# A change to a kernel

A Trainium2 kernel in raw Bass. Each change is traced through the code before it is run; then its result is given, and at the end why.

## The inputs

The reference program's inputs, by name, type and shape:

~~~text
x: float32 [16, 112, 256]
ctx_768: float32 [16, 375, 192]
L0_xattn_Wq1: float32 [256, 1024]
L0_xattn_Wk1: float32 [256, 1024]
L0_xattn_Wv1: float32 [256, 1024]
L0_xattn_Wo1: float32 [1024, 256]
L0_xattn_bo1: float32 [256]
L0_xattn_Wq2: float32 [256, 1024]
L0_xattn_Wk2: float32 [192, 1024]
L0_xattn_Wv2: float32 [192, 1024]
L0_xattn_Wo2: float32 [1024, 256]
L0_xattn_bo2: float32 [256]
L0_xattn_Wp: float32 [256, 2048]
L0_xattn_bp: float32 [2048]
L0_xattn_Wf: float32 [1024, 256]
L0_xattn_bf: float32 [256]
L0_xattn_g1: float32 [256]
L0_xattn_b1: float32 [256]
L0_xattn_g2: float32 [256]
L0_xattn_b2: float32 [256]
L0_xattn_g3: float32 [256]
L0_xattn_b3: float32 [256]
L1_xattn_Wq: float32 [256, 256]
L1_xattn_bq: float32 [256]
L1_xattn_Wk: float32 [192, 256]
L1_xattn_bk: float32 [256]
L1_xattn_Wv: float32 [192, 256]
L1_xattn_bv: float32 [256]
L1_xattn_Wo: float32 [256, 256]
L1_xattn_bo: float32 [256]
L1_xattn_ln_g: float32 [256]
L1_xattn_ln_b: float32 [256]
L1_xattn_W1: float32 [256, 1024]
L1_xattn_b1: float32 [1024]
L1_xattn_W2: float32 [1024, 256]
L1_xattn_b2: float32 [256]
~~~

## The kernel

This version passes the check below. Parts that the changes do not touch are left out, as marked.

~~~python
from contextlib import ExitStack
import concourse.bass as bass
from concourse import mybir
F32 = mybir.dt.float32
F32R = mybir.dt.float32r
ALU = mybir.AluOpType
ACT = mybir.ActivationFunctionType
AX = mybir.AxisListType
B, N, D = 16, 112, 256
S, C = 375, 192
H = 16
NP = H // 2
DH = 64
INNER = H * DH
DL = D // H
FF = 4 * D
KT = D // 128
ST = 126
NS = 3
SP = NS * ST
CR = C - 128
GB = 4
NG = B // GB
GT = GB * N
EPS = 1e-5
LAG = 3
PS = 4
def f32(ap):
    return ap.bitcast(F32)
# ... lines 30 to 32 left out
    sb = lambda name, shape, dt=F32: ctx.enter_context(nc.sbuf_tensor(name, shape, dt))
    k.x = sb("x_tokens", [N, 1 + B + GB, D])
    k.ident = sb("ident", [128, 128])
    k.stage = sb("w_stage", [128, 3, 2048])
    k.ctx_raw = sb("ctx", [ST, NS, C])
    k.vrows = sb("vector_rows", [NCOL, 128])
    k.consts = sb("vector_columns", [128, NCOL])
    k.bcast = sb("bias_rows", [N, 3, D])
    k.half = sb("minus_half", [N, GB])
    k.eps = sb("eps", [N, GB])
    k.ones = sb("ones", [128, 1])
    k.psum = ctx.enter_context(nc.psum_tensor("banks", [128, 8, 512], F32))
    k.bank = [k.psum[:, i, :] for i in range(8)]
    k.sem = lambda name: ctx.enter_context(nc.semaphore(name))
# ... lines 47 to 79 left out
    def __init__(self, nc, sb, sem, p, src, gain, shift, norm=True):
# ... lines 81 to 85 left out
        self.xh = sb(p + "ln_out", [N, GB, D])
        self.yf = sb(p + "xT", [128, KT, GT])
        self.hi = sb(p + "xT_hi", [128, KT, GT], F32R)
        self.lo = sb(p + "xT_lo", [128, KT, GT], F32R)
# ... lines 90 to 94 left out
        self.norm_done = sem(p + "ln_norm_done")
        self.turned = sem(p + "ln_turned")
        self.full_done = sem(p + "ln_full_done")
        self.hi_done = sem(p + "ln_hi_done")
        self.lo_done = sem(p + "ln_lo_done")
# ... lines 100 to 128 left out
    def pe_turn(self, nc, pe, k, g, banks):
        for b in range(GB):
            pe.wait_ge(self.norm_done, g * GB + b + 1)
            for t in range(KT):
                nc.tensor.transpose(banks[t][:, b * N:(b + 1) * N], self.xh[:, b, t * 128:(t + 1) * 128],
                                    k.ident[0:N, 0:N]).then_inc(self.turned, 1)
# ... lines 135 to 163 left out
def mm3(nc, out, wh, wl, xh, xl, kt, last=True):
    for t in range(kt):
        nc.tensor.matmul(out, wh(t), xh(t), start=(t == 0), stop=False)
        nc.tensor.matmul(out, wh(t), xl(t), start=False, stop=False)
        ins = nc.tensor.matmul(out, wl(t), xh(t), start=False, stop=(t == kt - 1))
    return ins
def self_attention(nc, k, a, nxt):
    with ExitStack() as ctx:
        sb = lambda name, shape, dt=F32: ctx.enter_context(nc.sbuf_tensor("A_" + name, shape, dt))
        sem = phase_semaphores(k, 0)
        wh = [sb(f"w{w}_hi", [128, KT, INNER], F32R) for w in "qkv"]
        wl = [sb(f"w{w}_lo", [128, KT, INNER], F32R) for w in "qkv"]
        wo = sb("wo", [128, NP, D])
        gb_rows = sb("gain_shift_rows", [2 * KT, 128])
        first_gb = sb("gain_shift", [128, 2 * KT])
        ln = LN(nc, sb, sem, "", k.x, first_gb[:, 0:KT], first_gb[:, KT:2 * KT])
# ... lines 180 to 184 left out
        oT = sb("oT", [128, NP, N])
        nm = sb("neg_max", [N, 2, 2, 4])
        sm = sb("sums", [N, 2, 2, 4])
        rc = sb("rsums", [N, 2, 2, 4])
        tmp = sb("attn_out", [N, D])
        SB, TB = k.psum[:, 0:4, :], k.bank[4:6]
        OB, YB = k.bank[6], k.bank[7]
        wo_in, w_hi, w_lo, wv_lo = sem("wo_in"), sem("w_hi"), sem("w_lo"), sem("wv_lo")
        gb_in, gb_turned, gb_set = sem("gain_shift_in"), sem("gain_shift_turned"), sem("gain_shift_set")
        init = sem("init")
        qk_mm, q_out, k_out = sem("qk_mm"), sem("q_out"), sem("k_out")
        v_mm, v_act, v_dve = sem("v_mm"), sem("v_act"), sem("v_dve")
        s_done, max_done, exp_done = sem("scores_done"), sem("max_done"), sem("exp_done")
        rcp_done, norm_done, t_done = sem("rcp_done"), sem("norm_done"), sem("turned")
        pt_act, pt_dve, av_done, o_out = sem("probsT_act"), sem("probsT_dve"), sem("av_done"), sem("oT_out")
        y_done, y_out, x_done = sem("y_done"), sem("y_out"), sem("x_done")
        STEPS = 2 * GB
        EXP0, PT0, O0, Y0, X0 = 16, 1, 1, 1, 1
# ... lines 203 to 263 left out
            def queries(g, u):
                act.wait_ge(qk_mm, g * 2 * NP + 2 * u + 1)
                nc.scalar.activation(q[:, u, :], SB[:, 0, 0:GT], ACT.Copy, scale=DH ** -0.5).then_inc(q_out, 1)
# ... lines 267 to 272 left out
            def pt_evac(i):
                act.wait_ge(t_done, 2 * i + 1)
                nc.scalar.activation(PT[:, 0, :, :].rearrange("p u n -> p (u n)"), TB[0][0:N, 0:4 * N], ACT.Copy
                                     ).then_inc(pt_act, 1)
# ... lines 277 to 331 left out
            def keys(g, u):
                dve.wait_ge(qk_mm, g * 2 * NP + 2 * u + 2)
                nc.vector.tensor_copy(kk[:, u, :], SB[:, 1, 0:GT]).then_inc(k_out, 1)
# ... lines 335 to 346 left out
            def pt_evac(i):
                dve.wait_ge(t_done, 2 * i + 2)
                nc.vector.tensor_copy(PT[:, 1, :, :].rearrange("p u n -> p (u n)"), TB[1][0:N, 0:4 * N]
                                      ).then_inc(pt_dve, 1)
# ... lines 351 to 357 left out
            def x_update(t):
                dve.wait_ge(y_out, Y0 + t + 1)
                xt = k.x[:, bass.ds(t, 1), :].rearrange("p a d -> p (a d)")
                nc.vector.tensor_tensor(xt, xt, tmp[:, :], ALU.add).then_inc(x_done, 1)
# ... lines 362 to 428 left out
            def turn(i, par):
                pe.wait_ge(pt_act, i + PT0)
                pe.wait_ge(pt_dve, i + PT0)
                for j in range(2):
                    pe.wait_ge(norm_done, 2 * i + j + 1)
                    for u in range(4):
                        ins = nc.tensor.transpose(TB[j][0:N, u * N:(u + 1) * N], P[:, par, j, u, :], k.ident[0:N, 0:N])
                    ins.then_inc(t_done, 1)
# ... lines 437 to 464 left out
            def new_values(g, n):
                b, c = n // 2, slice(512 * (n % 2), 512 * (n % 2 + 1))
                tok = slice(b * N, (b + 1) * N)
                mm3(nc, (OB, YB)[n % 2][0:N, :], lambda t: ln.hi[:, t, tok], lambda t: ln.lo[:, t, tok],
                    lambda t: wh[2][:, t, c], lambda t: wl[2][:, t, c], KT).then_inc(v_mm, 1)
# ... lines 470 to 529 left out
def mm5(nc, out, lh, rh, turned):
    (w, wl), (c0, c0l, c1) = (rh, lh) if turned else (lh, rh)
    passes = [(w[0], c0), (w[0], c0l), (wl[0], c0), (w[1], c1), (wl[1], c1)]
    for i, (x, y) in enumerate(passes):
        ins = nc.tensor.matmul(out, y if turned else x, x if turned else y, start=(i == 0), stop=(i == 4))
    return ins
# ... lines 536 to 542 left out
        self.T = sb("ctxT", [128, 3, SP], F32R)
        self.loaded = sem("ctx_loaded")
        self.turned = sem("ctx_turned")
        self.hi_done = sem("ctx_hi_done")
        self.lo_done = sem("ctx_lo_done")
# ... lines 548 to 579 left out
def cross_attention(nc, k, a, nxt):
    with ExitStack() as ctx:
        sb = lambda name, shape, dt=F32: ctx.enter_context(nc.sbuf_tensor("B_" + name, shape, dt))
        sem = phase_semaphores(k, 1)
        wqh, wkh, wvh = [sb(f"w{w}_hi", [128, 2, INNER], F32R) for w in "qkv"]
        wql, wkl, wvl = [sb(f"w{w}_lo", [128, 2, INNER], F32R) for w in "qkv"]
        wo = sb("wo", [128, NP, D])
        ln = LN(nc, sb, sem, "", k.x, k.consts[:, 5:7], k.consts[:, 7:9])
# ... lines 588 to 596 left out
        oT = sb("oT", [128, NP, N])
        nm = sb("neg_max", [N, PS, 2])
        sm = sb("sums", [N, PS, 2])
        rc = sb("rsums", [N, PS, 2])
        tmp = sb("attn_out", [N, D])
        SB, TB, OB, YB, PJ = k.bank[0:2], k.bank[2:4], k.bank[4], k.bank[5], k.bank[6:8]
        wo_in, w_hi, w_lo, wv_lo, init = sem("wo_in"), sem("w_hi"), sem("w_lo"), sem("wv_lo"), sem("init")
        q_mm, q_act, q_dve, qh_done, ql_done = sem("q_mm"), sem("q_act"), sem("q_dve"), sem("qh"), sem("ql")
        k_mm, k_hi, k_lo = sem("k_mm"), sem("k_hi_done"), sem("k_lo_done")
        v_mm, v_out = sem("v_mm"), sem("v_out")
        s_done, max_done, exp_done = sem("scores_done"), sem("max_done"), sem("exp_done")
        rcp_done, norm_done, t_done = sem("rcp_done"), sem("norm_done"), sem("turned")
        pt_act, pt_dve, av_done, o_out = sem("probsT_act"), sem("probsT_dve"), sem("av_done"), sem("oT_out")
        y_half, y_done, y_out, x_done = sem("y_half_done"), sem("y_done"), sem("y_out"), sem("x_done")
        EXP0, NORM0, T0, PT0, AV0, O0, Y0 = 2, NP - 1, PS + NP - LAG, 1 + NP - LAG, 2 + NP - LAG - 1, 1 + 1, 1
# ... lines 612 to 652 left out
        def _(act):
# ... lines 654 to 670 left out
            def pt_evac(t, u):
                act.wait_ge(t_done, PS + (t + 1) * NP + u + 1)
                act.wait_ge(av_done, (t + 1) * NP + u + 1)
                nc.scalar.activation(PT[:, u % 2, 0, :, :].rearrange("p s n -> p (s n)"), TB[0][0:ST, 0:NS * N],
                                     ACT.Copy).then_inc(pt_act, 1)
# ... lines 676 to 680 left out
            def keys(t, u, bank):
                act.wait_ge(k_mm, t * NP + u + 1)
                nc.scalar.activation(kh[:, u, :], bank[:, 0:SP], ACT.Copy).then_inc(k_hi, 1)
# ... lines 684 to 716 left out
        def _(dve):
# ... lines 718 to 753 left out
            def pt_evac(t, u):
                dve.wait_ge(t_done, PS + (t + 1) * NP + u + 1)
                dve.wait_ge(av_done, (t + 1) * NP + u + 1)
                nc.vector.tensor_copy(PT[:, u % 2, 1, :, :].rearrange("p s n -> p (s n)"), TB[1][0:ST, 0:NS * N]
                                      ).then_inc(pt_dve, 1)
            def keys(t, u, bank):
                dve.wait_ge(k_hi, t * NP + u + 1)
                nc.vector.tensor_tensor(kl[:, u, :], bank[:, 0:SP], f32(kh[:, u, :]), ALU.subtract).then_inc(k_lo, 1)
            def x_update(t):
                dve.wait_ge(y_done, t + 2)
                dve.wait_ge(x_done, t + 1)
                nc.vector.tensor_tensor(tmp[:, :], YB[0:N, 0:D], k.bcast[:, 1, :], ALU.add).then_inc(y_out, 1)
                dve.wait_ge(y_out, Y0 + t + 2)
                xt = k.x[:, bass.ds(t + 1, 1), :].rearrange("p a d -> p (a d)")
                nc.vector.tensor_tensor(xt, xt, tmp[:, :], ALU.add).then_inc(x_done, 1)
# ... lines 769 to 799 left out
        def _(pe):
# ... lines 801 to 807 left out
            def keys(t, u, bank):
                m = slice(128 * u, 128 * (u + 1))
                mm5(nc, bank[:, 0:SP], ([wkh[:, i, m] for i in range(2)], [wkl[:, i, m] for i in range(2)]),
                    cx.cols(slice(0, SP)), False).then_inc(k_mm, 1)
            def new_values(t, u):
                h, s = u // NS, u % NS
                n = slice(512 * h, 512 * (h + 1))
                mm5(nc, PJ[1][0:ST, :], cx.cols(slice(ST * s, ST * (s + 1))),
                    ([wvh[:, i, n] for i in range(2)], [wvl[:, i, n] for i in range(2)]), True).then_inc(v_mm, 1)
            def scores(t, u):
# ... lines 818 to 827 left out
            def turn(t, u):
# ... lines 829 to 836 left out
            def values(t, u):
# ... lines 838 to 852 left out
            def project(t, part):
# ... lines 854 to 912 left out
def feed_forward(nc, k, a, nxt, p, gated, load_out, wp_raw, wf_raw, wp_name, wf_name, cols, src, gain, shift):
    with ExitStack() as ctx:
        sb = lambda name, shape, dt=F32: ctx.enter_context(nc.sbuf_tensor(p + name, shape, dt))
        sem = phase_semaphores(k, 0)
# ... lines 917 to 921 left out
        ln = LN(nc, sb, sem, "", src, gain, shift)
        hi, lo = [[b, sb("xT_odd" + n, [128, KT, GT], F32R)] for b, n in ((ln.hi, "_hi"), (ln.lo, "_lo"))]
# ... lines 924 to 928 left out
        AB, GBK, YB, TB = k.bank[0:2], k.bank[2:4], k.bank[4:6], k.bank[6:8]
# ... lines 930 to 932 left out
        yT_done, y_turned, x_done = sem("yT_done"), sem("y_turned"), sem("x_done")
# ... lines 934 to 1004 left out
        def _(dve):
# ... lines 1006 to 1031 left out
            with dve.Fori(0, NG // 2) as pair:
                for odd in range(2):
# ... lines 1034 to 1054 left out
                    for i in range(GB // 2):
                        dve.wait_ge(y_turned, g * GB + 2 * i + 2)
                        xt = k.x[:, bass.ds(g * GB + 2 * i + 1, 2), :].rearrange("p a d -> p (a d)")
# ... lines 1058 to 1108 left out
def narrow_attention(nc, k, a, nxt):
    with ExitStack() as ctx:
        sb = lambda name, shape, dt=F32: ctx.enter_context(nc.sbuf_tensor("D_" + name, shape, dt))
        sem = phase_semaphores(k, 1)
        MT, SLOTS = H // 4, 2 * D
        wqh, wql = [sb(f"wq_{n}", [128, 2, SLOTS], F32R) for n in ("hi", "lo")]
        wkh, wkl = [sb(f"wk_{n}", [128, 2, D], F32R) for n in ("hi", "lo")]
        wvh, wvl = [sb(f"wv_{n}", [128, 2, D], F32R) for n in ("hi", "lo")]
        wo = sb("wo", [128, MT, D])
        ln = LN(nc, sb, sem, "", k.x, None, None, norm=False)
        bq, bk = k.consts[:, 45:49], k.consts[:, 49:51]
        ctx_full = sb("ctx_full", [128, 2, SP])
        ctxT = sb("ctxT", [128, 2, 3, SP], F32R)
        qg = sb("q_group", [128, MT, GT])
        qh = sb("q_hi", [128, MT, N], F32R)
        ql = sb("q_lo", [128, MT, N], F32R)
        kf = sb("k_full", [128, SP])
        kh = sb("k_hi", [128, 2, SP], F32R)
        kl = sb("k_lo", [128, 2, SP], F32R)
        v = sb("v", [ST, 2, NS, H, 2, DL])
# ... lines 1129 to 1134 stand in the diff
        sm = sb("sums", [N, 2, H])
        rc = sb("rsums", [N, H])
        rce = sb("rsums_wide", [N, H, 32])
        bqs = sb("bq_scaled", [128, MT])
        SB, TB = k.psum[:, 0:4, :], k.psum[:, 4:6, :]
        OB, PJ = k.bank[6], k.bank[7]
# ... lines 1141 to 1157 stand in the diff
        def _(sp):
            sp.dma_start(bv[:, :, :].rearrange("p h d -> p (h d)"),
                         a["L1_xattn_bv"].rearrange("(o n) -> o n", o=1).to_broadcast([ST, D])).then_inc(bv_in, 16)
            wos = a["L1_xattn_Wo"].rearrange("(c j s d) n -> j d c s n", c=2, j=4, s=2)
            for j in range(4):
                for r in range(2):
                    for c in range(2):
                        at = 32 * j + DL * r
                        sp.dma_start(wo[at:at + DL, 2 * c:2 * c + 2, :], wos[j, :, c, :, :]).then_inc(wo_in, 16)
# ... lines 1167 to 1178 stand in the diff
            for w in (wqh, wql):
                nc.gpsimd.memset(f32(w[:, :, :].rearrange("p t n -> p (t n)")), 0.0).then_inc(wq_zero, 1)
            nc.gpsimd.memset(k.y[:, 1 + B:1 + B + GB, :], 0.0).then_inc(k.ypad_set, 1)
            nc.gpsimd.memset(P[:, :, :, :], 0.0).then_inc(init, 1)
            nc.gpsimd.memset(PT[:, :, :], 0.0).then_inc(init, 1)
            nc.gpsimd.memset(v[:, 1, :, :, 0, :].rearrange("p s h d -> p (s h) d"), 0.0).then_inc(init, 1)
# ... lines 1185 to 1188 left out
            def queries_split(g, t, b, m):
                nc.gpsimd.tensor_tensor(qh[:, m, :], qg[:, m, b * N:(b + 1) * N],
                                        k.ones[:, :].to_broadcast([128, N]), ALU.mult).then_inc(qh_done, 1)
                pool.wait_ge(qh_done, t * MT + m + 1)
                nc.gpsimd.tensor_tensor(ql[:, m, :], qg[:, m, b * N:(b + 1) * N], f32(qh[:, m, :]),
                                        ALU.subtract).then_inc(ql_done, 1)
            def keys_split(n, c):
                pool.wait_ge(k_out, n + 1)
                nc.gpsimd.tensor_tensor(kh[:, c, :], kf[:, :], k.ones[:, :].to_broadcast([128, SP]), ALU.mult
                                        ).then_inc(k_hi, 1)
# ... lines 1199 to 1223 stand in the diff
                    for m in range(MT):
                        if m == 1:
# ... lines 1226 to 1251 stand in the diff
            act.wait_ge(wq_zero, 2)
            for t in range(2):
                to = wqh[:, t, :].rearrange("p (c s j r d) -> p c s j r d", c=2, s=2, j=4, r=2)
                raw = raws["q"][:, t, :].rearrange("p (c j s d) -> p c j s d", c=2, j=4, s=2)
                for s in range(2):
                    nc.scalar.activation(to[:, :, s, :, s, :], raw[:, :, :, s, :], ACT.Copy).then_inc(w_hi, 1)
            act.wait_ge(k.w_in["L1_xattn_Wv"], CONTEXT_LOADS)
            nc.scalar.activation(wvh[:, :, :], raws["v"], ACT.Copy).then_inc(w_hi, 1)
# ... lines 1260 to 1266 stand in the diff
            def exps(i, t, odd, m, half):
                act.wait_ge(max_done, 2 * i + half + 1)
                for j in range(2 * half, 2 * half + 2):
                    nc.scalar.activation(P[:, m % 2, j, 0:S], SB[0:N, j, 0:S], ACT.Exp, bias=nm[:, m % 2, j:j + 1],
                                         accum_out=sm[:, odd, 4 * m + j:4 * m + j + 1]).then_inc(exp_done, 1)
            def keys(n, c):
                act.wait_ge(k_mm, n + 1)
# ... lines 1274 to 1284 stand in the diff
                                     ).then_inc(q_act, 1)
            act.wait_ge(k_mm, 1)
            nc.scalar.activation(kf[:, :], PJ[:, 0:SP], ACT.Identity, bias=bk[:, 0:1]).then_inc(k_out, 1)
# ... lines 1288 to 1337 stand in the diff
                to = wql[:, t, :].rearrange("p (c s j r d) -> p c s j r d", c=2, s=2, j=4, r=2)
                hi = f32(wqh[:, t, :]).rearrange("p (c s j r d) -> p c s j r d", c=2, s=2, j=4, r=2)
                raw = raws["q"][:, t, :].rearrange("p (c j s d) -> p c j s d", c=2, j=4, s=2)
                for s in range(2):
                    nc.vector.tensor_tensor(to[:, :, s, :, s, :], raw[:, :, :, s, :], hi[:, :, s, :, s, :], ALU.subtract
                                            ).then_inc(w_lo, 1)
# ... lines 1344 to 1355 stand in the diff
                dve.wait_ge(t_done, 2 * i + 2)
                nc.vector.tensor_copy(PT[:, 2:4, :], TB[0:ST, :, 0:NS * N]).then_inc(pt_dve, 1)
            def two_values(n, odd, bank):
                dve.wait_ge(v_mm, n)
                nc.vector.tensor_copy(v[:, odd, 0:2, :, 0, :], bank[0:ST, 0:2 * D].rearrange("p (s h d) -> p s h d", s=2, d=DL)
                                      ).then_inc(v_out, 1)
            def last_values(n, odd, bank):
                dve.wait_ge(v_mm, n)
                nc.vector.tensor_copy(v[:, odd, 2, :, 0, :], bank[0:ST, 0:D].rearrange("p (h d) -> p h d", d=DL)
                                      ).then_inc(v_out, 1)
            def rsums(t, odd):
                dve.wait_ge(exp_done, EXP0 + 16 * t)
# ... lines 1368 to 1457 stand in the diff
                          ([wvh[:, i, :] for i in range(2)], [wvl[:, i, :] for i in range(2)]), True)
                if s:
                    ins.then_inc(v_mm, 1)
            def queries(m, bank):
                n = slice(128 * m, 128 * (m + 1))
                mm3(nc, bank[:, 0:GT], lambda t: wqh[:, t, n], lambda t: wql[:, t, n],
                    lambda t: ln.hi[:, t, :], lambda t: ln.lo[:, t, :], KT).then_inc(q_mm, 1)
            def scores(t, m):
# ... lines 1466 to 1468 left out
                for p, (x, y) in enumerate(((qh, kh), (qh, kl), (ql, kh))):
                    for j in range(4):
                        r = slice(32 * j, 32 * j + 32)
                        ins = nc.tensor.matmul(SB[0:N, j, 0:SP], x[r, m, :], y[r, m // 2, :], start=(p == 0),
                                               stop=(p == 2), tile_position=(32 * j, 0))
                ins.then_inc(s_done, 1)
            def turn(m, half):
                for j in range(2):
                    for s in range(NS):
# ... lines 1478 to 1483 stand in the diff
                        h = 8 * (m // 2) + 2 * j + m % 2
                        ins = nc.tensor.matmul(OB[32 * j:32 * j + 32, m * N:(m + 1) * N],
                                               v[:, odd, s, h, :, :].rearrange("p r d -> p (r d)"),
# ... lines 1487 to 1608 stand in the diff
        resident(nc, ctx, k)
        k.shared = ({}, {})
# ... lines 1611 to 1674 left out
~~~

## The check

Each version is built for the chip and then run in the instruction-level simulator with its race detector on. The run must end, and the outputs must be finite and agree with the reference within bounds. A version can fail by a data race, a semaphore race, a deadlock, NaN or inf, wrong values, a read of memory that it has not written, or a refusal by the build. The simulator fills memory that was never written with NaN and refuses most reads of bytes that still belong to an earlier tile.

## Change 1, to the kernel above

~~~diff
--- before.py
+++ after.py
@@ -1129,6 +1129,7 @@
         bv = sb("bv_rows", [ST, H, DL])
         P = sb("probs", [N, 2, 4, SP])
         PT = sb("probsT", [ST, 4, NS * N])
+        o_raw = sb("o_raw", [128, MT * N])
         oT = sb("oT", [128, MT * N])
         rbs = sb("rsums_turned", [128, MT * N])
         nm = sb("neg_max", [N, 2, 4])
@@ -1141,17 +1142,19 @@
         wo_in, w_hi, w_lo, init, wq_zero = sem("wo_in"), sem("w_hi"), sem("w_lo"), sem("init"), sem("wq_zeroed")
         q_mm, q_act, q_dve, qh_done, ql_done = sem("q_mm"), sem("q_act"), sem("q_dve"), sem("qh"), sem("ql")
         c_loaded, c_turned = sem("ctx_loaded"), sem("ctx_turned")
-        c_act, c_dve = sem("ctx_out_act"), sem("ctx_out_dve")
+        c_out, l_out = sem("ctx_out"), sem("ln_pairs_out")
         c_hi, c_lo = sem("ctx_hi_done"), sem("ctx_lo_done")
         k_mm, k_out, k_hi, k_lo = sem("k_mm"), sem("k_out"), sem("k_hi_done"), sem("k_lo_done")
         v_mm, v_out, bv_in, bv_set = sem("v_mm"), sem("v_out"), sem("bv_in"), sem("bv_set")
         s_done, max_done, exp_done = sem("scores_done"), sem("max_done"), sem("exp_done")
         t_done, pt_act, pt_dve = sem("turned"), sem("probsT_act"), sem("probsT_dve")
-        rcp_done, rce_done, rb_mm, rb_out = sem("rcp_done"), sem("rcp_wide"), sem("rsums_mm"), sem("rsums_out")
+        rcp_done, rce_done, rb_mm = sem("rcp_done"), sem("rcp_wide"), sem("rsums_mm")
+        rb_act, rb_dve, raw_out = sem("rsums_out_act"), sem("rsums_out_dve"), sem("o_raw_out")
         av_done, o_out = sem("av_done"), sem("oT_out")
         y_done, y_out = sem("y_done"), sem("y_out")
         x_done, bqs_set = sem("x_done"), sem("bq_scaled")
-        S0, EXP0, PT0, Y0 = 4, 4, 1, 1
+        EXP0, Y0 = 4, 1
+        SPARE = NS * N
         CTX_LOADS = Context.LOADS
         block = ctx.enter_context(nc.Block(no_gpsimd_drain=True))
         @block.sync
@@ -1167,12 +1170,12 @@
             nxt(sp)
             clear_semaphores(sp, k, 0)
             with sp.Fori(1, B) as t:
-                sp.wait_ge(c_turned, t)
+                sp.wait_ge(c_turned, NS * t)
                 load_context(sp, k.ctx_raw, a["ctx_768"], t, c_loaded)
             for n in range(2):
-                sp.wait_ge(c_turned, B + n)
+                sp.wait_ge(c_turned, NS * (B + n))
                 load_context(sp, k.ctx_raw, a["ctx_768"], 0, c_loaded)
-            sp.wait_ge(c_turned, B + 2)
+            sp.wait_ge(c_turned, NS * (B + 2))
             sp.wait_ge(ln.lo_done, (NG + 1) * KT)
         @block.gpsimd
         def _(pool):
@@ -1199,25 +1202,33 @@
                 pool.wait_ge(k_hi, n + 1)
                 nc.gpsimd.tensor_tensor(kl[:, c, :], kf[:, :], f32(kh[:, c, :]), ALU.subtract).then_inc(k_lo, 1)
             def context_split(t, odd):
-                pool.wait_ge(c_act, t)
-                pool.wait_ge(c_dve, t)
+                pool.wait_ge(c_out, NS * t)
                 nc.gpsimd.tensor_tensor(ctxT[:, odd, 0, :], ctx_full[:, 0, :], k.ones[:, :].to_broadcast([128, SP]),
                                         ALU.mult).then_inc(c_hi, 1)
-                nc.gpsimd.tensor_tensor(ctxT[0:CR, odd, 2, :], ctx_full[0:CR, 1, :],
-                                        k.ones[0:CR, :].to_broadcast([CR, SP]), ALU.mult).then_inc(c_hi, 1)
+                nc.gpsimd.tensor_tensor(ctxT[:, odd, 2, :], ctx_full[:, 1, :], k.ones[:, :].to_broadcast([128, SP]),
+                                        ALU.mult).then_inc(c_hi, 1)
                 pool.wait_ge(c_hi, 2 * t + 1)
                 nc.gpsimd.tensor_tensor(ctxT[:, odd, 1, :], ctx_full[:, 0, :], f32(ctxT[:, odd, 0, :]), ALU.subtract
                                         ).then_inc(c_lo, 1)
                 pool.wait_ge(c_hi, 2 * t + 2)
                 pool.wait_ge(c_lo, 2 * t + 1)
-                nc.gpsimd.tensor_tensor(ctxT[CR:128, odd, 2, :], ctx_full[0:CR, 1, :], f32(ctxT[0:CR, odd, 2, :]),
+                nc.gpsimd.tensor_tensor(ctxT[0:CR, odd, 2, :], ctx_full[CR:128, 1, :], f32(ctxT[CR:128, odd, 2, :]),
                                         ALU.subtract).then_inc(c_lo, 1)
                 pool.wait_ge(c_lo, 2 * t + 2)
+            def o_scaled(t):
+                pool.wait_ge(raw_out, t + 1)
+                pool.wait_ge(rb_dve, t + 1)
+                pool.wait_ge(rb_act, t + 1)
+                nc.gpsimd.tensor_tensor(oT[:, :], o_raw[:, :], rbs[:, :], ALU.mult).then_inc(o_out, 1)
+            def x_update(t):
+                pool.wait_ge(y_out, Y0 + t + 1)
+                xt = k.x[:, bass.ds(t, 1), :].rearrange("p a d -> p (a d)")
+                yt = k.y[:, bass.ds(t, 1), :].rearrange("p a d -> p (a d)")
+                nc.gpsimd.tensor_tensor(xt, xt, yt, ALU.add).then_inc(x_done, 1)
             keys_split(0, 0)
             for m in range(MT):
                 pool.wait_ge((q_act, q_dve)[m % 2], m // 2 + 1)
                 queries_split(0, 0, 0, m)
-            context_split(1, 1)
             with pool.Fori(0, NG) as g:
                 for b in range(GB):
                     t = g * GB + b
@@ -1226,26 +1237,32 @@
                             keys_split(2 * t + 1, 1)
                         if m == 3:
                             keys_split(2 * t + 2, 0)
-                        pool.wait_ge(s_done, S0 + 4 * t + m + 1)
+                        pool.wait_ge(s_done, 4 * t + m + 1)
                         if b == 3:
-                            pool.wait_ge((q_act, q_dve, q_dve, q_act)[m], 2 * g + 3 + (m >= 2))
+                            pool.wait_ge((q_dve, q_act)[m % 2], 2 * g + 3 + m // 2)
                         queries_split(g, t + 1, (b + 1) % GB, m)
+                        if m == 0:
+                            context_split(t + 1, 1 - b % 2)
+                        if m == 1:
+                            o_scaled(t)
                         if m == 3:
-                            context_split(t + 2, b % 2)
+                            x_update(t)
                         if b == 2 and m < KT:
-                            pool.wait_ge(ln.full_done, (g + 1) * KT + m + 1)
+                            pool.wait_ge(l_out, GB * (g + 1))
                             nc.gpsimd.tensor_tensor(ln.hi[:, m, :], ln.yf[:, m, :], k.ones[:, :].to_broadcast([128, GT]),
                                                     ALU.mult).then_inc(ln.hi_done, 1)
                         if b == 2 and m >= KT:
                             pool.wait_ge(ln.hi_done, (g + 1) * KT + m - KT + 1)
                             nc.gpsimd.tensor_tensor(ln.lo[:, m - KT, :], ln.yf[:, m - KT, :], f32(ln.hi[:, m - KT, :]),
                                                     ALU.subtract).then_inc(ln.lo_done, 1)
+            o_scaled(B)
+            x_update(B)
         @block.scalar
         def _(act):
             raws = {w: k.stage[:, 2, 512 * i:512 * (i + 1)].rearrange("p (t n) -> p t n", t=2) for i, w in enumerate("qkv")}
-            act.wait_ge(c_turned, 1)
+            act.wait_ge(c_turned, NS)
             nc.scalar.activation(ctxT[:, 0, 0, :], PJ[:, 0:SP], ACT.Copy).then_inc(c_hi, 1)
-            nc.scalar.activation(ctxT[0:CR, 0, 2, :], OB[0:CR, 0:SP], ACT.Copy).then_inc(c_hi, 1)
+            nc.scalar.activation(ctxT[CR:128, 0, 2, :], OB[CR:128, 0:SP], ACT.Copy).then_inc(c_hi, 1)
             act.wait_ge(k.w_in["L1_xattn_Wk"], CONTEXT_LOADS)
             nc.scalar.activation(wkh[:, :, :], raws["k"], ACT.Copy).then_inc(w_hi, 1)
             act.wait_ge(k.w_in["L1_xattn_Wq"], 16)
@@ -1260,7 +1277,6 @@
             ln.act_full(nc, act, 0, (TB[:, 0, :], TB[:, 1, :]))
             ln.act_round(nc, act, 0)
             act.sem_inc(exp_done, EXP0)
-            act.sem_inc(pt_act, PT0)
             def pt_evac(i):
                 act.wait_ge(t_done, 2 * i + 1)
                 nc.scalar.activation(PT[:, 0:2, :], TB[0:ST, :, 0:NS * N], ACT.Copy).then_inc(pt_act, 1)
@@ -1274,11 +1290,17 @@
                 act.wait_ge(k_lo, n)
                 nc.scalar.activation(kf[:, :], PJ[:, 0:SP], ACT.Identity, bias=bk[:, c:c + 1]).then_inc(k_out, 1)
             def rsums(t):
-                act.wait_ge(rb_mm, t + 1)
-                nc.scalar.activation(rbs[:, :], TB[:, 0, 0:MT * N], ACT.Copy).then_inc(rb_out, 1)
-            def context_out(t, bank):
-                act.wait_ge(c_turned, t + 1)
-                nc.scalar.activation(ctx_full[:, 0, :], bank[:, 0:SP], ACT.Copy).then_inc(c_act, 1)
+                act.wait_ge(rb_mm, 2 * t + 2)
+                nc.scalar.activation(rbs[:, 2 * N:4 * N].rearrange("p (j n) -> p j n", j=2), TB[:, :, SPARE:SPARE + N],
+                                     ACT.Copy).then_inc(rb_act, 1)
+            def raw_values(t):
+                act.wait_ge(av_done, 4 * t + 1)
+                nc.scalar.activation(o_raw[:, :], OB[:, 0:MT * N], ACT.Copy).then_inc(raw_out, 1)
+            def context_out(t, s):
+                act.wait_ge(c_turned, NS * t + s + 1)
+                act.wait_ge(c_lo, 2 * t)
+                nc.scalar.activation(ctx_full[:, :, ST * s:ST * (s + 1)], TB[:, :, SPARE:SPARE + ST], ACT.Copy
+                                     ).then_inc(c_out, 1)
             def queries(n, m, bank):
                 act.wait_ge(q_mm, n)
                 nc.scalar.activation(qg[:, m, :], bank[:, 0:GT], ACT.Identity, bias=bqs[:, m:m + 1], scale=DL ** -0.5
@@ -1288,50 +1310,50 @@
             act.wait_ge(bqs_set, 1)
             queries(1, 0, SB[:, 0, :])
             queries(3, 2, SB[:, 2, :])
-            context_out(1, PJ)
+            act.wait_ge(c_turned, NS + 2)
+            nc.scalar.activation(ctx_full[:, :, 0:2 * ST], TB[:, :, 0:2 * ST], ACT.Copy).then_inc(c_out, 2)
             with act.Fori(0, NG) as g:
                 for b in range(GB):
                     t = g * GB + b
                     for m in range(MT):
                         i = 4 * t + m
-                        if b == 1 and m == 0:
-                            ln.act_full(nc, act, g + 1, (TB[:, 0, :], TB[:, 1, :]))
-                        if b == 3 and m == 0:
-                            act.wait_ge(ql_done, 4 * t + 1)
-                            queries(g * MT + 5, 0, TB[:, 0, :])
+                        pt_evac(i)
+                        if m == 0:
+                            context_out(t + 1, 2)
                         if m == 1:
                             rsums(t)
-                        if b == 3 and m == 2:
-                            act.wait_ge(ql_done, 4 * t + 4)
-                            queries(g * MT + 8, 3, TB[:, 1, :])
-                        if m == 3:
-                            context_out(t + 2, TB[:, 0, :])
-                        pt_evac(i)
+                            raw_values(t)
+                        if m >= 2:
+                            context_out(t + 2, m - 2)
                         exps(i, t, b % 2, m, 0)
+                        if m % 2 == 0 and b == 3:
+                            keys(2 * t + 1 + m // 2, 1 - m // 2)
                         exps(i, t, b % 2, m, 1)
-                        if m == 0:
-                            keys(2 * t + 1, 1)
-                        if m == 2:
-                            keys(2 * t + 2, 0)
+                        if m % 2 == 0 and b != 3:
+                            keys(2 * t + 1 + m // 2, 1 - m // 2)
+                        if m % 2 and b == 3:
+                            act.wait_ge(ql_done, 4 * t + m + 1)
+                            queries(g * MT + MT + m + 1, m, PJ)
             pt_evac(4 * B)
+            context_out(B + 1, 2)
             rsums(B)
+            raw_values(B)
         @block.vector
         def _(dve):
-            dve.sem_inc(pt_dve, PT0)
             dve.sem_inc(y_out, Y0)
             nc.vector.tensor_scalar(bqs[:, :], bq, DL ** -0.5, None, ALU.mult).then_inc(bqs_set, 1)
             for b in range(GB):
                 ln.dve_norm(nc, dve, 0, b, True)
             dve.wait_ge(c_hi, 2)
             nc.vector.tensor_tensor(ctxT[:, 0, 1, :], PJ[:, 0:SP], f32(ctxT[:, 0, 0, :]), ALU.subtract).then_inc(c_lo, 1)
-            nc.vector.tensor_tensor(ctxT[CR:128, 0, 2, :], OB[0:CR, 0:SP], f32(ctxT[0:CR, 0, 2, :]), ALU.subtract
+            nc.vector.tensor_tensor(ctxT[0:CR, 0, 2, :], OB[CR:128, 0:SP], f32(ctxT[CR:128, 0, 2, :]), ALU.subtract
                                     ).then_inc(c_lo, 1)
             for w in (wkl, wvl):
-                nc.vector.memset(f32(w[CR:128, 1, :]), 0.0).then_inc(init, 1)
+                nc.vector.memset(f32(w[0:CR, 1, :]), 0.0).then_inc(init, 1)
             raws = {w: k.stage[:, 2, 512 * i:512 * (i + 1)].rearrange("p (t n) -> p t n", t=2) for i, w in enumerate("qkv")}
             dve.wait_ge(w_hi, 1)
             nc.vector.tensor_tensor(wkl[:, 0, :], raws["k"][:, 0, :], f32(wkh[:, 0, :]), ALU.subtract)
-            nc.vector.tensor_tensor(wkl[0:CR, 1, :], raws["k"][0:CR, 1, :], f32(wkh[0:CR, 1, :]), ALU.subtract
+            nc.vector.tensor_tensor(wkl[CR:128, 1, :], raws["k"][CR:128, 1, :], f32(wkh[CR:128, 1, :]), ALU.subtract
                                     ).then_inc(w_lo, 1)
             dve.wait_ge(w_hi, 5)
             for t in range(2):
@@ -1344,12 +1366,12 @@
             ln.dve_rest(nc, dve, 0)
             dve.wait_ge(w_hi, 6)
             nc.vector.tensor_tensor(wvl[:, 0, :], raws["v"][:, 0, :], f32(wvh[:, 0, :]), ALU.subtract)
-            nc.vector.tensor_tensor(wvl[0:CR, 1, :], raws["v"][0:CR, 1, :], f32(wvh[0:CR, 1, :]), ALU.subtract
+            nc.vector.tensor_tensor(wvl[CR:128, 1, :], raws["v"][CR:128, 1, :], f32(wvh[CR:128, 1, :]), ALU.subtract
                                     ).then_inc(w_lo, 1)
             nc.vector.memset(sm[:, 1, :], 1.0).then_inc(init, 1)
             def maxima(i, m, half):
                 if half == 0:
-                    dve.wait_ge(s_done, S0 + i + 1)
+                    dve.wait_ge(s_done, i + 1)
                 nc.vector.tensor_reduce(nm[:, m % 2, 2 * half:2 * half + 2], SB[0:N, 2 * half:2 * half + 2, 0:S], AX.X,
                                         ALU.max, negate=True).then_inc(max_done, 1)
             def pt_evac(i):
@@ -1368,90 +1390,72 @@
                 nc.vector.reciprocal(rc[:, :], sm[:, odd, :]).then_inc(rcp_done, 1)
                 dve.wait_ge(rcp_done, t + 1)
                 nc.vector.tensor_copy(rce[:, :, :], rc[:, :].unsqueeze(2).to_broadcast([N, H, 32])).then_inc(rce_done, 1)
-            def o_scaled(t):
-                dve.wait_ge(rb_out, t + 1)
-                dve.wait_ge(av_done, 4 * t + 2)
-                nc.vector.tensor_tensor(oT[:, :], OB[:, 0:MT * N], rbs[:, :], ALU.mult).then_inc(o_out, 1)
-            def context_out(t, bank):
-                dve.wait_ge(c_turned, t + 1)
-                nc.vector.tensor_copy(ctx_full[0:CR, 1, :], bank[0:CR, 0:SP]).then_inc(c_dve, 1)
+            def rsums_out(t):
+                dve.wait_ge(rb_mm, 2 * t + 1)
+                nc.vector.tensor_copy(rbs[:, 0:2 * N].rearrange("p (j n) -> p j n", j=2), TB[:, :, SPARE:SPARE + N]
+                                      ).then_inc(rb_dve, 1)
+            def tokens_turned(g, b):
+                dve.wait_ge(ln.turned, (g * GB + b + 1) * KT)
+                dve.wait_ge(ln.lo_done, g * KT)
+                nc.vector.tensor_copy(ln.yf[:, :, b * N:(b + 1) * N], TB[:, :, SPARE:SPARE + N]).then_inc(l_out, 1)
             def y_update(t):
                 dve.wait_ge(y_done, t + 1)
                 yt = k.y[:, bass.ds(t, 1), :].rearrange("p a d -> p (a d)")
-                nc.vector.tensor_tensor(yt, PJ[0:N, 0:D], k.bcast[:, 2, :], ALU.add).then_inc(y_out, 1)
-            def x_update(t):
-                dve.wait_ge(y_out, Y0 + t + 1)
-                xt = k.x[:, bass.ds(t, 1), :].rearrange("p a d -> p (a d)")
-                yt = k.y[:, bass.ds(t, 1), :].rearrange("p a d -> p (a d)")
-                nc.vector.tensor_tensor(xt, xt, yt, ALU.add).then_inc(x_done, 1)
+                nc.vector.tensor_tensor(yt, PJ[0:N, D:2 * D], k.bcast[:, 2, :], ALU.add).then_inc(y_out, 1)
             def queries(n, m, bank):
                 dve.wait_ge(q_mm, n)
                 nc.vector.tensor_scalar(qg[:, m, :], bank[:, 0:GT], bq[:, m:m + 1], DL ** -0.5, ALU.add, ALU.mult
                                         ).then_inc(q_dve, 1)
             two_values(1, 0, OB)
-            last_values(2, 0, TB[:, 0, :])
+            last_values(2, 0, PJ)
             queries(2, 1, SB[:, 1, :])
             queries(4, 3, SB[:, 3, :])
-            context_out(1, TB[:, 1, :])
-            dve.wait_ge(v_out, 2)
+            dve.wait_ge(v_out, 1)
             nc.vector.memset(OB[:, 0:MT * N], 0.0).then_inc(init, 1)
             with dve.Fori(0, NG) as g:
                 for b in range(GB):
                     t = g * GB + b
                     for m in range(MT):
                         i = 4 * t + m
-                        if m == 0 and b != 3:
+                        if m == 0:
                             rsums(t, 1 - b % 2)
-                        if m == 0 and b == 3:
-                            dve.wait_ge(ql_done, 4 * t + 2)
-                            queries(g * MT + 6, 1, TB[:, 1, :])
-                        if m == 1 and b == 3:
-                            dve.wait_ge(ql_done, 4 * t + 3)
-                            queries(g * MT + 7, 2, TB[:, 1, :])
-                        if m == 1:
-                            o_scaled(t)
-                        if m == 2:
-                            last_values(2 * (t + 2), 1 - b % 2, TB[:, 0, :])
-                        if m == 3:
-                            context_out(t + 2, TB[:, 1, :])
                         maxima(i, m, 0)
                         maxima(i, m, 1)
                         pt_evac(i)
-                        if m == 0 and b == 3:
-                            rsums(t, 1 - b % 2)
+                        if m == 0:
+                            rsums_out(t)
+                        if b == 0 and m == 3:
+                            tokens_turned(g + 1, 0)
+                        if b == 1 and m >= 1:
+                            tokens_turned(g + 1, m)
                         if m == 1:
                             two_values(2 * (t + 1) + 1, 1 - b % 2, PJ)
                         if m == 3:
+                            dve.wait_ge(y_done, t + 1)
+                            last_values(2 * (t + 2), 1 - b % 2, PJ)
                             y_update(t)
-                            x_update(t)
                         if b == 0:
                             ln.dve_norm(nc, dve, g + 1, m)
+                        if m % 2 == 0 and b == 3:
+                            dve.wait_ge(ql_done, 4 * t + m + 1)
+                            queries(g * MT + MT + m + 1, m, PJ)
             rsums(B, 1)
             pt_evac(4 * B)
-            o_scaled(B)
+            rsums_out(B)
             y_update(B)
-            x_update(B)
         @block.tensor
         def _(pe):
-            def context_turn(banks):
-                for s in range(NS):
-                    cols = slice(ST * s, ST * (s + 1))
-                    nc.tensor.transpose(banks[0][:, cols], k.ctx_raw[:, s, 0:128], k.ident[0:ST, 0:ST])
-                    ins = nc.tensor.transpose(banks[1][0:CR, cols], k.ctx_raw[:, s, 128:C], k.ident[0:ST, 0:ST])
-                ins.then_inc(c_turned, 1)
+            def context_turn(s, a_out, b_out):
+                nc.tensor.transpose(a_out, k.ctx_raw[:, s, 0:128], k.ident[0:ST, 0:ST])
+                nc.tensor.transpose(b_out, k.ctx_raw[:, s, C - 128:C], k.ident[0:ST, 0:ST]).then_inc(c_turned, 1)
             pe.wait_ge(k.first_ctx_in[1], CTX_LOADS)
-            context_turn((PJ, OB))
+            for s in range(NS):
+                context_turn(s, PJ[:, ST * s:ST * (s + 1)], OB[:, ST * s:ST * (s + 1)])
             ln.pe_turn(nc, pe, k, 0, (TB[:, 0, :], TB[:, 1, :]))
-            pe.sem_inc(s_done, S0)
-            def keys(odd, c, lo, hi):
+            def keys(odd, c):
                 n = slice(128 * c, 128 * (c + 1))
-                hs, ls, mix = [ctxT[:, odd, i, :] for i in range(3)]
-                passes = [(wkh[:, 0, n], hs), (wkh[:, 0, n], ls), (wkl[:, 0, n], hs), (wkh[:, 1, n], mix),
-                          (wkl[:, 1, n], mix)]
-                for p in range(lo, hi):
-                    ins = nc.tensor.matmul(PJ[:, 0:SP], passes[p][0], passes[p][1], start=(p == 0), stop=(p == 4))
-                if hi == 5:
-                    ins.then_inc(k_mm, 1)
+                mm5(nc, PJ[:, 0:SP], ([wkh[:, i, n] for i in range(2)], [wkl[:, i, n] for i in range(2)]),
+                    [ctxT[:, odd, i, :] for i in range(3)], False).then_inc(k_mm, 1)
             def new_values(odd, s, out):
                 n = slice(ST * s, ST * (s + 1))
                 ins = mm5(nc, out, [ctxT[:, odd, i, n] for i in range(3)],
@@ -1478,6 +1482,17 @@
                         ins = nc.tensor.transpose(TB[0:ST, j, s * N:(s + 1) * N],
                                                   P[:, m % 2, 2 * half + j, ST * s:ST * (s + 1)], k.ident[0:N, 0:N])
                 ins.then_inc(t_done, 1)
+            def rsums(half):
+                for j in range(2):
+                    m = 2 * half + j
+                    ins = nc.tensor.transpose(TB[:, j, SPARE:SPARE + N],
+                                              rce[:, 4 * m:4 * m + 4, :].rearrange("p j r -> p (j r)"), k.ident[0:N, 0:N])
+                ins.then_inc(rb_mm, 1)
+            def tokens_turn(g, b):
+                pe.wait_ge(ln.norm_done, g * GB + b + 1)
+                for j in range(KT):
+                    nc.tensor.transpose(TB[:, j, SPARE:SPARE + N], ln.xh[:, b, j * 128:(j + 1) * 128], k.ident[0:N, 0:N]
+                                        ).then_inc(ln.turned, 1)
             def values(odd, m):
                 for s in range(NS):
                     for j in range(4):
@@ -1487,122 +1502,120 @@
                                                PT[:, j, s * N:(s + 1) * N], start=(s == 0), stop=(s == NS - 1),
                                                tile_position=(0, 32 * j))
                 ins.then_inc(av_done, 1)
-            def rsums():
+            def project():
                 for m in range(MT):
-                    ins = nc.tensor.transpose(TB[:, 0, m * N:(m + 1) * N],
-                                              rce[:, 4 * m:4 * m + 4, :].rearrange("p j r -> p (j r)"), k.ident[0:N, 0:N])
-                ins.then_inc(rb_mm, 1)
-            def project(lo, hi):
-                for m in range(lo, hi):
-                    ins = nc.tensor.matmul(PJ[0:N, 0:D], oT[:, m * N:(m + 1) * N], wo[:, m, :], start=(m == 0),
+                    ins = nc.tensor.matmul(PJ[0:N, D:2 * D], oT[:, m * N:(m + 1) * N], wo[:, m, :], start=(m == 0),
                                            stop=(m == MT - 1))
-                if hi == MT:
-                    ins.then_inc(y_done, 1)
+                ins.then_inc(y_done, 1)
             pe.wait_ge(w_lo, 1)
             pe.wait_ge(c_lo, 2)
-            keys(0, 0, 0, 5)
+            keys(0, 0)
             pe.wait_ge(ln.lo_done, KT)
             pe.wait_ge(w_lo, 6)
             new_values(0, 0, OB[0:ST, 0:D])
             new_values(0, 1, OB[0:ST, D:2 * D])
-            new_values(0, 2, TB[0:ST, 0, 0:D])
             for m in range(MT):
                 queries(m, SB[:, m, :])
             pe.wait_ge(k_out, 1)
+            new_values(0, 2, PJ[0:ST, 0:D])
             pe.wait_ge(c_loaded, CTX_LOADS)
-            context_turn((PJ, TB[:, 1, :]))
+            for s in range(NS - 1):
+                context_turn(s, TB[:, 0, ST * s:ST * (s + 1)], TB[:, 1, ST * s:ST * (s + 1)])
             pe.wait_ge(init, 7)
+            pe.wait_ge(c_out, 2)
+            context_turn(NS - 1, TB[:, 0, SPARE:SPARE + ST], TB[:, 1, SPARE:SPARE + ST])
+            turn(3, 0)
             pe.wait_ge(bv_set, 2 * NS)
             pe.wait_ge(wo_in, 16 * 16)
             pe.wait_ge(q_act, 2)
             pe.wait_ge(q_dve, 2)
             pe.wait_ge(v_out, 2)
-            pe.wait_ge(c_act, 1)
-            pe.wait_ge(c_dve, 1)
             with pe.Fori(0, NG) as g:
                 for b in range(GB):
                     t, odd = g * GB + b, b % 2
                     for m in range(MT):
                         i = 4 * t + m
-                        pe.wait_ge(pt_act, i + PT0)
-                        pe.wait_ge(pt_dve, i + PT0)
-                        if m == 2:
-                            pe.wait_ge(o_out, t + 1)
-                            pe.wait_ge(v_out, 2 * (t + 1))
-                        values(odd if m >= 2 else 1 - odd, (m - 2) % 4)
-                        if b == 1 and m == 0:
-                            ln.pe_turn(nc, pe, k, g + 1, (TB[:, 0, :], TB[:, 1, :]))
-                        if b == 3 and m == 0:
-                            pe.wait_ge(ln.lo_done, (g + 2) * KT)
-                            queries(0, TB[:, 0, :])
-                            queries(1, TB[:, 1, :])
-                        if m == 1:
+                        scores(t, m)
+                        pe.wait_ge(pt_act, i + 1)
+                        if m == 0:
+                            pe.wait_ge(c_out, NS * (t + 1))
                             pe.wait_ge(rce_done, t + 1)
-                            rsums()
-                        if b == 3 and m == 1:
-                            queries(2, TB[:, 1, :])
-                        if m == 2:
-                            new_values(1 - odd, 2, TB[0:ST, 0, 0:D])
-                        if b == 3 and m == 2:
-                            queries(3, TB[:, 1, :])
-                        if m == 3:
-                            pe.wait_ge(c_loaded, (t + 2) * CTX_LOADS)
-                            context_turn((TB[:, 0, :], TB[:, 1, :]))
-                        scores(t, m)
-                        if b == 1 and m == 0:
-                            pe.wait_ge(ln.full_done, (g + 2) * KT)
-                        if b == 3 and m == 0:
-                            pe.wait_ge(q_act, 2 * g + 3)
-                            pe.wait_ge(q_dve, 2 * g + 3)
-                        if m == 1:
-                            pe.wait_ge(rb_out, t + 1)
-                        if b == 3 and m == 1:
-                            pe.wait_ge(q_dve, 2 * g + 4)
-                        if m == 2:
-                            pe.wait_ge(v_out, 2 * (t + 2))
-                        if b == 3 and m == 2:
-                            pe.wait_ge(q_act, 2 * g + 4)
-                        if m == 3:
-                            pe.wait_ge(c_act, t + 2)
-                            pe.wait_ge(c_dve, t + 2)
-                        turn((m - 1) % 4, 0)
+                            rsums(0)
+                            turn(3, 1)
+                        else:
+                            if m == 1:
+                                pe.wait_ge(rb_act, t + 1)
+                            else:
+                                pe.wait_ge(c_out, NS * (t + 1) + m - 1)
+                            if b == 0 and m == 3:
+                                tokens_turn(g + 1, 0)
+                            if b == 1:
+                                tokens_turn(g + 1, m)
+                            turn(m - 1, 1)
                         if m == 0:
                             pe.wait_ge(y_out, t + Y0)
-                            keys(odd, 1, 0, 3)
+                            pe.wait_ge(q_act, 2 * g + 2)
+                            keys(odd, 1)
                         if m == 1:
                             pe.wait_ge(k_out, 2 * t + 2)
                             pe.wait_ge(c_lo, 2 * (t + 2))
+                            if b == 3:
+                                pe.wait_ge(q_dve, 2 * g + 3)
                             new_values(1 - odd, 0, PJ[0:ST, 0:D])
+                            new_values(1 - odd, 1, PJ[0:ST, D:2 * D])
                         if m == 2:
-                            keys(1 - odd, 0, 0, 3)
+                            pe.wait_ge(v_out, 2 * (t + 1) + 1)
+                            if b == 3:
+                                pe.wait_ge(q_act, 2 * g + 3)
+                            keys(1 - odd, 0)
                         if m == 3:
                             pe.wait_ge(k_out, 2 * t + 3)
-                            project(0, 2)
-                        pe.wait_ge(pt_act, i + PT0 + 1)
-                        turn((m - 1) % 4, 1)
+                            if b == 3:
+                                pe.wait_ge(q_dve, 2 * g + 4)
+                            new_values(1 - odd, 2, PJ[0:ST, 0:D])
+                            pe.wait_ge(o_out, t + 1)
+                            project()
+                        pe.wait_ge(pt_dve, i + 1)
+                        if m == 1:
+                            pe.wait_ge(raw_out, t + 1)
+                            pe.wait_ge(v_out, 2 * (t + 1))
+                        values(1 - odd if m == 0 else odd, (m - 1) % 4)
+                        if b == 3:
+                            if m == 0:
+                                pe.wait_ge(ln.lo_done, (g + 2) * KT)
+                            if m % 2 == 0:
+                                pe.wait_ge(k_out, 2 * t + 2 + m // 2)
+                            if m == 1:
+                                pe.wait_ge(v_out, 2 * (t + 1) + 1)
+                            if m == 3:
+                                pe.wait_ge(y_out, t + 1 + Y0)
+                            queries(m, PJ)
+                        pe.wait_ge(exp_done, 16 * t + 4 * m + 2 + EXP0)
                         if m == 0:
-                            keys(odd, 1, 3, 5)
-                        if m == 1:
-                            new_values(1 - odd, 1, PJ[0:ST, D:2 * D])
-                        if m == 2:
-                            keys(1 - odd, 0, 3, 5)
-                        if m == 3:
-                            project(2, 4)
-            pe.wait_ge(pt_act, 4 * B + PT0)
-            pe.wait_ge(pt_dve, 4 * B + PT0)
-            values(1, 2)
+                            pe.wait_ge(rb_dve, t + 1)
+                            rsums(1)
+                            turn(0, 0)
+                        else:
+                            if b == 0 and m == 3:
+                                pe.wait_ge(l_out, GB * g + 1)
+                            if b == 1:
+                                pe.wait_ge(l_out, GB * g + m + 1)
+                            pe.wait_ge(c_loaded, (t + 2) * CTX_LOADS)
+                            context_turn(m - 1, TB[:, 0, SPARE:SPARE + ST], TB[:, 1, SPARE:SPARE + ST])
+                            turn(m, 0)
+            pe.wait_ge(pt_act, 4 * B + 1)
+            pe.wait_ge(c_out, NS * (B + 1))
             pe.wait_ge(exp_done, 16 * B + EXP0)
-            turn(3, 0)
-            pe.wait_ge(pt_act, 4 * B + PT0 + 1)
+            pe.wait_ge(rce_done, B + 1)
+            rsums(0)
             turn(3, 1)
-            pe.wait_ge(pt_act, 4 * B + PT0 + 1)
-            pe.wait_ge(pt_dve, 4 * B + PT0 + 1)
-            pe.wait_ge(rce_done, B + 1)
-            rsums()
+            pe.wait_ge(pt_dve, 4 * B + 1)
             values(1, 3)
+            pe.wait_ge(rb_dve, B + 1)
+            rsums(1)
             pe.wait_ge(o_out, B + 1)
             pe.wait_ge(y_out, B + Y0)
-            project(0, 4)
+            project()
 def program(nc, a, out):
     with ExitStack() as ctx:
         k = Core()
~~~

### Trace

1. The diff by hunk.
 - Tensors: adds `o_raw` [128, 448] fp32.
 - Semaphores: `c_out`, `l_out`, `rb_act`, `rb_dve` and `raw_out` replace `c_act`, `c_dve` and `rb_out`. `S0` and `PT0` go. `SPARE` = 336.
 - SP: `c_turned` counts three per context.
 - Pool: hi/lo halves swap in `ctxT[:, odd, 2]`; gains `o_scaled` and `x_update`; `context_split(t+1)` moves to m=0.
 - ACT: evacuates `TB[:, :, SPARE:...]`, copies `OB` to `o_raw`, and takes odd queries from `PJ`.
 - PE: one turn moves to the end of each trip; small transposes use the spare columns; the projection goes to `PJ[0:N, D:2*D]`.

2. Mixed context rows. `k.ctx_raw[:, s, C - 128:C]` turns channels 64..191, so rows 64..127 hold channels 128..191. Hi stays there and lo goes to rows 0..63. `wkl`/`wvl` are zeroed on 0:64 and filled on 64:128. `wkh` is rounded over all 128 rows of a stage whose halves the old code also needed equal; that load is left out. Pool first writes hi over all rows, then overwrites rows 0..63 after `wait_ge(c_hi, 2*t+2)`, which also covers reads across Pool cores. On DVE only one input is PSUM and one is SBUF. The algebra holds.

3. Context counts. The initial turns make `c_turned` 3; contexts 1.0 and 1.1 make it 5 = `NS + 2`; 1.2 makes 6. Trip t=0, m=1 makes 7 = 3·2+0+1. The end is 3+3+48 = 54 = `NS*(B+2)`. `c_out` starts at 2, then `context_out(1,2)` makes 3, which `context_split(1)` awaits. At t=0, m=2 PE awaits 3+1 = 4, context 2.0. Last: 51 = `NS*(B+1)`. `c_lo` is 2+2·16 = 34 at t=15, and PE asks 2·17 = 34. Does `context_out(2,0)` overwrite `ctx_full` under Pool? It waits for `c_lo` 4, the end of split 1.

4. ctxT slot reuse. Split t+1 overwrites the slot of t-1, last read by `keys(odd,1)` of trip t-1. Pool has passed `s_done` 4t+1, issued later on PE, whose matmuls complete in program order.

5. Turn counts. The pre-loop `turn(3,0)` gives `t_done` 1; trip i gives 2i+2 and 2i+3. ACT's `pt_evac(i)` awaits 2i+1, DVE's 2i+2. PE awaits `pt_act` i+1 before half 1 and `pt_dve` i+1 before values and the next half 0. Could ACT overwrite `PT[:, 0:2]` under `values`? Count 2i+1 comes from the turn after the values of trip i-1, so they are finished.

6. TB as a bank, since the Trainium skill says that two engines in one bank and quadrant collide even at different columns. ACT's spare read follows its `pt_evac`. Before PE writes TB it awaits `c_out` 3(t+1) at m=0, `rb_act` t+1 at m=1, and `c_out` 3(t+1)+m-1 at m=2,3. DVE's spare reads are closed by `rb_dve` at m=0, `l_out` 4g+1 at b=0, m=3, and `l_out` 4g+m+1 at b=1. Columns end at 336+126 = 462, inside 512. No overlap remains.

7. Tokens. `ln.turned` is 8 after group 0; (4+0+1)·2 = 10 fits the first new one. `l_out` reaches 4(g+1), Pool's wait. Overwriting `yf` awaits `lo_done` (g+1)·2. Does `dve_norm` need `full_done`, no longer incremented in the loop? Those lines are left out; the printed waits no longer use it.

8. PJ, run for b=3. At m=0 keys are read by ACT (`k_out` 2t+2), then queries(0) by DVE. m=1 awaits `q_dve` 2g+3, writes values 0 and 1, awaits `v_out` 2(t+1)+1, then queries(1). m=2 awaits `q_act` 2g+3, keys, `k_out` 2t+3, queries(2). m=3 awaits `q_dve` 2g+4, then values 2 and project. DVE waits for `y_done` before reading values 2, so it does not read during the projection. `y_out` t+2 opens queries(3), and the next m=0 awaits `q_act` 2(g+1)+2 = 2g+4. For b other than 3 the same chain lacks only the queries. At the start, `k_out` 1 precedes value 2 and `v_out` 2 precedes the loop.

9. Does this order cycle? At b=3, m=0 Pool awaits queries(0); PE needs only ACT's keys, placed after exps half 0, and `lo_done` 2(g+2) from b=2. DVE issues queries(0) after `rsums_out`, whose producer is earlier on PE. At m=3 PE awaits `o_out` t+1, made by Pool at m=1 from `raw_out` and the sums, all from earlier PE work. There is no cycle in the printed waits.

10. Output path. `av_done` 4t+1 is the trip m=0 values, and `raw_values(t)` copies OB then. PE awaits `raw_out` t+1 before overwriting OB. `o_raw`, `rbs` and `oT` reuse follows PE's earlier `o_out` t wait and project(t-1). At t=0, OB columns 0..335 are zeros from the memset, and columns 336..447 come from `values(1,3)` on zeroed probabilities. `init` totals 3+4 = 7. `o_scaled` on Pool has SBUF operands only, so it is legal.

11. Tail. PE awaits `pt_act` 65, `c_out` 51, `exp_done` 260 and `rce_done` 17, then `rsums(0)`, `turn(3,1)`, `pt_dve` 65, `values(1,3)`, `rb_dve` 17 and `rsums(1)`. ACT finds `rb_mm` 34 and `av_done` 65. Could the last project meet ACT's query read of PJ? ACT's `raw_values(B)` is later in its strict queue, and `o_out` 17 depends on it.

12. End of block. `nc.Block(no_gpsimd_drain=True)` now ends Pool with `x_update(B)`, whose `x_done` increment has no printed wait. Before, Pool's last line was `pool.wait_ge(c_lo, 2 * t + 2)`, and `x_update` stood on DVE. Can the next phase clear `x_done`, or read `k.x[:, 16]`, before Pool finishes? The Trainium skill says that Pool's later instructions are not a barrier between its cores. The block's exit and the next phase's clear and LN waits are left out, so this stays open: a possible semaphore or data race.

13. Space and scores. `o_raw` adds 1792 bytes per partition; no total can be formed. The first lines of `scores` are left out. `s_done` loses its offset of 4 together with both printed readers, Pool's and DVE's, so they agree.

14. Weighing. The counts, bank handoffs and buffer reuse close on every printed trip, the TB sharing by the `c_out`, `rb_act`, `rb_dve` and `l_out` waits. The riskiest new access in the loop is the spare-column traffic, closed by `pe.wait_ge(c_out, NS * (t + 1) + m - 1)`. The main open place is Pool's last `x_update`, which rests on unseen block-exit behaviour. The forecast is a pass; if it fails, a semaphore race at the phase's end is likeliest.

Verdict before the run: it passes the check (chance of passing: 62 in 100).

### Result

The version passed the check. It also gave the right result on a Trainium2 chip.

## Why change 1 passed

A near version failed with a data race:

~~~text
PsumBankConflict: PSUM bank conflict (core 0): DVE READ(banks) and the earlier PE WRITE(banks) both use PSUM bank 7, partitions 0-31, and nothing orders them: the earlier instruction is PE instruction #6387 and engine DVE is only synchronized with PE instructions through #6383.
Prior Instruction I-6331 :  PE Matmult out=[dt.float32@banks_set+3840:[[4096, 112], [1, 256]]] in=[dt.float32@D_wo_set+768:[[1024, 128], [1, 256]], dt.float32@D_oT_set+336:[[448, 128], [1, 112]]] start_tensor_calc=False stop_tensor_calc=True tile_size=(128, 128) tile_position=(0, 0)  update:S[odd_y_done]++1
[cut]
~~~

From that version to this one:

~~~diff
--- before.py
+++ after.py
@@ -1432,4 +1432,5 @@
                             two_values(2 * (t + 1) + 1, 1 - b % 2, PJ)
                         if m == 3:
+                            dve.wait_ge(y_done, t + 1)
                             last_values(2 * (t + 2), 1 - b % 2, PJ)
                             y_update(t)
~~~

The weak point is the end of each token in bank 7. At `m == 3` PE issues `new_values(1 - odd, 2, PJ[0:ST, 0:D])`, waits for `o_out`, then runs `project()` into `PJ[0:N, D:2*D]`. The values increment `v_mm` before the projection. With only `dve.wait_ge(v_mm, n)`, `last_values` could read columns 0..255 while PE wrote 256..511.

The near version shows this. Its PE write starts at 3840 = 7·512 + 256, reads `D_wo_set` and updates `odd_y_done`, so it is the last projection matmul, #6387. DVE was synchronized only through #6383, four matmuls earlier, which fits the values' increment. The message does not name the DVE line; `last_values` is likely, since the added line directly precedes it.

`dve.wait_ge(y_done, t + 1)` makes DVE wait for #6387. PE's next PJ write waits for `y_out`, which follows both DVE reads. The deciding rule is the message's and the Trainium skill's PSUM page's: two engines must not use one bank and quadrant together, even at disjoint columns.

Before the change, the third values were read from `TB[:, 0, :]` and the projection used PJ, so those two used different banks; `y_update` already waited for `y_done`.

The trace in hindsight. The forecast was right. Step 8 decided it: "DVE waits for `y_done` before reading values 2, so it does not read during the projection" is exactly the protection the near version lacked. Step 14 named the spare columns as the riskiest access, while the shown failure was in PJ. Step 7's doubt over `full_done` and step 12's over Pool's final `x_update` rested on left-out lines; the pass settles both for the simulator's check, and the correct chip result adds that no harm appeared in that run. Steps 2 and 13 also left unseen lines open.

To carry over. When two matmul outputs with separate semaphores are packed into different columns of one PSUM bank, check that a reader of the first also waits for any second write that PE may already have started. Then check that PE's next write waits for that reader.
